# Thinning semaphore waits in the attention and cross-attention phases, re-basing the column-max counter, and peeling one trip of the quantised FFN vector loop

A Trainium2 kernel in raw Bass, reviewed for correctness before it was run.

## The reference

~~~python
import numpy as np
import jax
import jax.numpy as jnp
def _softmax(x, axis=-1):
    return jax.nn.softmax(x, axis=axis)
def _gelu(x):
    return jax.nn.gelu(x, approximate=True)
def _silu(x):
    return jax.nn.silu(x)
def _sigmoid(x):
    return jax.nn.sigmoid(x)
def _layernorm(x, axis=-1, eps=1e-05):
    m = jnp.mean(x, axis=axis, keepdims=True)
    v = jnp.var(x, axis=axis, keepdims=True)
    return (x - m) / jnp.sqrt(v + eps)
def _scatter_add(tgt, idx, src, axis=0):
    return tgt.at[idx].add(src)
def _segment_sum(src, seg, n):
    return jax.ops.segment_sum(src, seg, n)
kernel_name = 'mk_decoder_preln_d1_seqx_r4_664bbf'
def setup_inputs(seed: int=0):
    np.random.seed(seed)
    _w = jnp.asarray
    def _rec_inputs():
        import jax
        import jax.numpy as jnp
        _rk = jax.random.key(seed)
        x = 0.0001212 + 1 * jax.random.normal(jax.random.fold_in(_rk, 1), (32, 128, 1024), jnp.float32)
        _lenS = 128 - jax.random.randint(jax.random.fold_in(_rk, 7), (32,), 0, max(1, 128 // 4) + 1, jnp.int32)
        _lenS2 = 128 - jax.random.randint(jax.random.fold_in(_rk, 8), (32,), 0, max(1, 128 // 4) + 1, jnp.int32)
        _ctx_4096P = jax.random.normal(jax.random.fold_in(_rk, 11), (32, 16, 1024), jnp.float32)
        _ctx_4096c = jax.random.dirichlet(jax.random.fold_in(_rk, 511), 0.3 * jnp.ones((16,), jnp.float32), (32, 128))
        _ctx_4096t = jnp.einsum('bsk,bkd->bsd', _ctx_4096c, _ctx_4096P)
        _ctx_4096t = _ctx_4096t * jax.lax.rsqrt(jnp.mean(jnp.square(_ctx_4096t)) + 1e-12) * 0.953939
        ctx_4096 = -0.000125008 + 0.999885 * (_ctx_4096t + 0.3 * jax.random.normal(jax.random.fold_in(_rk, 611), (32, 128, 1024), jnp.float32))
        return (x, ctx_4096)
    x, ctx_4096 = _rec_inputs()
    def _L0_attn_setup():
        import jax, jax.numpy as jnp
        import numpy as np
        HEADS = 32
        key = jax.random.key(seed)
        ks = jax.random.split(key, 5)
        H = 1024
        B, S = (2, 512)
        w_scale = 1.0 / np.sqrt(H)
        return {'x': jax.random.normal(ks[0], (B, S, H), dtype=jnp.float32), 'attn_qkvw': jax.random.normal(ks[1], (H, 3 * H), dtype=jnp.float32) * w_scale, 'attn_qkvb': jax.random.normal(ks[2], (3 * H,), dtype=jnp.float32) * 0.02, 'attn_ow': jax.random.normal(ks[3], (H, H), dtype=jnp.float32) * w_scale, 'attn_ob': jax.random.normal(ks[4], (H,), dtype=jnp.float32) * 0.02}
    _L0_attn_all = _L0_attn_setup()
    _L0_attn_in = {k: v for k, v in _L0_attn_all.items() if k in ('attn_qkvw', 'attn_qkvb', 'attn_ow', 'attn_ob')}
    del _L0_attn_all
    def _L0_xattn_setup():
        import jax, jax.numpy as jnp
        import numpy as np
        N, C, S = (16, 128, 1024)
        rng = jax.random.key(seed)
        k1, k2, k3 = jax.random.split(rng, 3)
        return {'key': jax.random.normal(k1, (N, C, S), dtype=jnp.float32), 'value': jax.random.normal(k2, (N, C, S), dtype=jnp.float32), 'query': jax.random.normal(k3, (N, C, S), dtype=jnp.float32)}
    _L0_xattn_all = _L0_xattn_setup()
    _L0_xattn_in = {k: v for k, v in _L0_xattn_all.items() if k in ()}
    del _L0_xattn_all
    def _L0_ffn_setup():
        import jax, jax.numpy as jnp
        import numpy as np
        THRESHOLD = 6.0
        N_OUTLIER_COLS = 16
        def _quantize_weight_rowwise(w):
            scb = jnp.max(jnp.abs(w), axis=1)
            cb = jnp.round(w * (127.0 / jnp.maximum(scb, 1e-08))[:, None])
            cb = jnp.clip(cb, -127.0, 127.0).astype(jnp.int8)
            return (cb, scb)
        key = jax.random.key(seed)
        kx, kw, kb, kc = jax.random.split(key, 4)
        B, S, D, O = (2, 512, 1024, 1024)
        x = jax.random.normal(kx, (B, S, D), dtype=jnp.float32)
        cols = jax.random.choice(kc, D, shape=(N_OUTLIER_COLS,), replace=False)
        x = x.at[:, :, cols].multiply(4.0)
        weight = jax.random.normal(kw, (O, D), dtype=jnp.float32) * 0.02
        bias = jax.random.normal(kb, (O,), dtype=jnp.float32) * 0.01
        return {'x': x, 'weight': weight, 'bias': bias}
    _L0_ffn_all = _L0_ffn_setup()
    _L0_ffn_in = {k: v for k, v in _L0_ffn_all.items() if k in ('weight', 'bias')}
    del _L0_ffn_all
    return {'x': x, 'ctx_4096': ctx_4096, 'L0_attn_attn_qkvw': _L0_attn_in['attn_qkvw'], 'L0_attn_attn_qkvb': _L0_attn_in['attn_qkvb'], 'L0_attn_attn_ow': _L0_attn_in['attn_ow'], 'L0_attn_attn_ob': _L0_attn_in['attn_ob'], 'L0_ffn_weight': _L0_ffn_in['weight'], 'L0_ffn_bias': _L0_ffn_in['bias']}
def reference(x, ctx_4096, L0_attn_attn_qkvw, L0_attn_attn_qkvb, L0_attn_attn_ow, L0_attn_attn_ob, L0_ffn_weight, L0_ffn_bias):
    import jax
    import jax.numpy as jnp
    def _L0_attn_ref(x, attn_qkvw, attn_qkvb, attn_ow, attn_ob):
        import jax, jax.numpy as jnp
        import numpy as np
        HEADS = 32
        B, S, H = x.shape
        hd = H // HEADS
        scale = 1.0 / np.sqrt(hd)
        qkv = x @ attn_qkvw + attn_qkvb
        qkv = qkv.reshape(B, S, 3, HEADS, hd)
        q = jnp.transpose(qkv[:, :, 0], (0, 2, 1, 3))
        k = jnp.transpose(qkv[:, :, 1], (0, 2, 1, 3))
        v = jnp.transpose(qkv[:, :, 2], (0, 2, 1, 3))
        scores = jnp.einsum('bhqd,bhkd->bhqk', q, k) * scale
        probs = jax.nn.softmax(scores, axis=-1)
        ctx = jnp.einsum('bhqk,bhkd->bhqd', probs, v)
        ctx = jnp.transpose(ctx, (0, 2, 1, 3)).reshape(B, S, H)
        return ctx @ attn_ow + attn_ob
    def _L0_xattn_ref(key, value, query):
        import jax, jax.numpy as jnp
        import numpy as np
        N, C, S = (16, 128, 1024)
        KC = key.shape[1]
        sim = jnp.einsum('ncs,nds->ncd', key, query) * KC ** (-0.5)
        sim = jax.nn.softmax(sim, axis=1)
        context = jnp.einsum('ncd,nds->ncs', sim, value)
        return context
    def _L0_ffn_ref(x, weight, bias):
        import jax, jax.numpy as jnp
        import numpy as np
        THRESHOLD = 6.0
        N_OUTLIER_COLS = 16
        def _quantize_weight_rowwise(w):
            scb = jnp.max(jnp.abs(w), axis=1)
            cb = jnp.round(w * (127.0 / jnp.maximum(scb, 1e-08))[:, None])
            cb = jnp.clip(cb, -127.0, 127.0).astype(jnp.int8)
            return (cb, scb)
        CB, SCB = _quantize_weight_rowwise(weight)
        B, S, D = x.shape
        xf = x.reshape(-1, D)
        outlier = jnp.any(jnp.abs(xf) > THRESHOLD, axis=0)
        x_int = jnp.where(outlier[None, :], 0.0, xf)
        x_out = jnp.where(outlier[None, :], xf, 0.0)
        row_absmax = jnp.maximum(jnp.max(jnp.abs(x_int), axis=1), 1e-08)
        Cx = jnp.round(x_int * (127.0 / row_absmax)[:, None]).astype(jnp.int8)
        acc = jnp.matmul(Cx.astype(jnp.int32), CB.T.astype(jnp.int32))
        out_i8 = acc.astype(jnp.float32) * (row_absmax[:, None] / 127.0) * (SCB[None, :] / 127.0)
        W_deq_T = CB.T.astype(jnp.float32) * (SCB / 127.0)[None, :]
        out = out_i8 + jnp.matmul(x_out, W_deq_T) + bias[None, :]
        return out.reshape(B, S, -1)
    x = x + _L0_attn_ref(_layernorm(x, axis=-1), L0_attn_attn_qkvw, L0_attn_attn_qkvb, L0_attn_attn_ow, L0_attn_attn_ob)
    x = x + _L0_xattn_ref(ctx_4096, ctx_4096, _layernorm(x, axis=-1))
    x = x + _L0_ffn_ref(_layernorm(x, axis=-1), L0_ffn_weight, L0_ffn_bias)
    return x
_drawn_inputs = setup_inputs
def setup_inputs(seed=0):
    import zlib
    import numpy as np
    out = dict(_drawn_inputs(seed))
    spreads = {}
    factors = {'L0_ffn_bias': 8.0}
    for name, (base, spread) in spreads.items():
        noise = np.random.default_rng([zlib.crc32(name.encode()), seed]).standard_normal(out[name].shape)
        drawn = base * np.exp(spread * noise) if base else spread * noise
        out[name] = jnp.asarray(drawn.astype(out[name].dtype))
    for name, factor in factors.items():
        out[name] = (out[name] * factor).astype(out[name].dtype)
    return out
~~~

## The kernel before

This version passed the check below.

Parts that the change does not touch are left out, as marked.

~~~python
from contextlib import ExitStack
import concourse.bass as bass
from concourse import mybir
F32 = mybir.dt.float32
F16 = mybir.dt.float16
I32 = mybir.dt.int32
ALU = mybir.AluOpType
ACT = mybir.ActivationFunctionType
AX = mybir.AxisListType
ABSMAX = bass.bass_isa.ReduceOp.absmax
P = 128
NBATCH, S, H = 32, 128, 1024
HEADS = 32
HD = H // HEADS
KT = H // P
GB = 2
NG = NBATCH // GB
GT = GB * S
QUADS = HEADS // 4
CW = 256
NC_QKV = 3 * H // CW
V_CHUNK = 2 * H // CW
HI, LO = 0, 1
PRODUCTS = ((HI, HI), (LO, HI), (HI, LO))
LN_EPS = 1e-5
XN_SCALE = 64.0
TOP = 2.0 ** 14
TINY = 2.0 ** -60
RSQRT_SEED = float(0x5F3759DF)
EXPONENT_BITS = 0x7F800000
ATT_SCALE = float(HD) ** -0.5
OUTLIER = 6.0
STACK = 3 * HD
STACK_INC = 4 * 16
SLOTS = 4 + QUADS
# ... lines 36 to 56 left out
RSQRT_STEPS = 11
def phase1(nc, sb, pb, sem, dram, shared):
# ... lines 59 to 124 left out
    pT_evac = sem("pT_evac")
    pv_ready = sem("pv_ready")
    ctx_hi = sem("ctx_hi")
    ctx_lo = sem("ctx_lo")
    ctx_out = sem("ctx_out")
    order = list(range(V_CHUNK, NC_QKV)) + [c for i in range(4) for c in (i, 4 + i)]
    at = {c: n for n, c in enumerate(order)}
# ... lines 132 to 181 left out
    def sp_ctx(sp, g):
# ... lines 183 to 186 left out
        for b in range(GB):
            sp.dma_start(ctx_d[bass.ds(g * GB + b, 1)].rearrange("a p c k s -> p (a c) k s"),
                         cT[:, b, :, :, :]).then_inc(ctx_out, 16)
    def sync(sp):
        sp_x(sp, 0)
        sp_chunk(sp, 0)
        with nc.allow_non_contiguous_dma(reason="3072 biases, once"):
            sp.dma_start(bcol[:, :], b_d.rearrange("(j p) -> p j", p=P)).then_inc(bias_in, 16)
        sp.dma_start(vbias[:, :], b_d[2 * H:3 * H].rearrange("(a n) -> a n", a=1).to_broadcast([P, H])
# ... lines 196 to 201 left out
        group(0, 0, first=True)
        with sp.Fori(0, NG // 2 - 1) as i:
            group(2 * i + 1, 1)
            group(2 * i + 2, 0)
        group(NG - 1, 1, last=True)
        sp_ctx(sp, NG - 1)
        sp.wait_ge(ctx_out, 32 * NG)
        settle(sp, shared)
    def gpsimd(po):
# ... lines 211 to 217 left out
        def slot(g, par, s, first):
            if first and s in late:
                chunk(at[late[s]])
            if s_quad(g, s, first):
                gq, j = s_quad(g, s, first)
                po.wait_ge(recip_done, 8 * gq + j + 1)
                for b in range(GB):
                    nc.gpsimd.tensor_tensor(
# ... lines 226 to 228 left out
        for n in range(early):
            chunk(n)
        for s in range(SLOTS):
            slot(0, 0, s, True)
        with po.Fori(0, NG // 2 - 1) as i:
            for s in range(SLOTS):
                slot(2 * i + 1, 1, s, False)
            for s in range(SLOTS):
                slot(2 * i + 2, 0, s, False)
        for s in range(SLOTS):
            slot(NG - 1, 1, s, False)
        for s in range(2):
            slot(NG, 0, s, False)
    def scalar(ac):
        def chunk(n):
            c = order[n]
            ac.wait_ge(w_scaled, n + 1)
            nc.scalar.activation(w[:, HI, :, c * CW:(c + 1) * CW], stage[:, n % 2, :, :], ACT.Copy,
                                 scale=wsc[:, 0, c:c + 1]).then_inc(w_hi, 1)
        def normalise(g):
            ac.wait_ge(ln_coef, g + 1)
            for b in range(GB):
                nc.scalar.activation(xg[:, b, :], xg[:, b, :], ACT.Identity, scale=nwt[:, 2, b:b + 1],
                                     bias=nwt[:, 3, b:b + 1]).then_inc(xn_ready, 1)
        def xt_hi(g, par, kt):
            ac.wait_ge(xT_tr, 8 * g + kt + 1)
            nc.scalar.activation(xT[par][:, HI, kt, :], xT_ps[:, :], ACT.Copy).then_inc(xT_hi, 1)
        def slot(g, par, s, first, last, tail=False):
            if c_quad(g, s, first):
                gq, j = c_quad(g, s, first)
                ac.wait_ge(pv_ready, 8 * gq + j + 1)
                wait(ac, ctx_out, 32 * gq)
                nc.scalar.activation(cT[:, :, HI, j, :], pv_ps[:, :, :], ACT.Copy, scale=vsc[:, 2:3]
                                     ).then_inc(ctx_hi, 1)
            if s_quad(g, s, first):
                gq, j = s_quad(g, s, first)
                for b in range(GB):
                    unit = 16 * gq + 2 * j + b
                    ac.wait_ge(negm_ready, unit + 1)
                    wait(ac, pT_ready, unit - 4 + 1)
                    for h in range(4):
                        ins = nc.scalar.activation(
                            probs[:, j % 2, b, h, :], sc_ps[b][:, h, :], ACT.Exp,
                            bias=negm[:, j % 2, b, h:h + 1], scale=escale[:, 0, j // 2:j // 2 + 1],
                            accum_out=sums[:, j % 2, b, h:h + 1])
                    ins.then_inc(exp_done, 1)
            if tail:
                return
            if s == 3 and not last:
                normalise(g + 1)
            if s >= 4:
                j = s - 4
                def evac(n):
                    ac.wait_ge(acc_ready, 20 * g + 4 + 2 * j + n + 1)
                    wait(ac, qk_split, 32 * g + 4 * (j - 1) + 2 * n + 2)
                    jj = n * KT + j
                    c = jj // 2
                    nc.scalar.activation(qk32[:, n, :], acc[n][:, 0:GT], ACT.Identity,
                                         scale=wsc[:, 5, c:c + 1], bias=bscaled[:, jj:jj + 1]
                                         ).then_inc(qk_evac, 1)
                evac(0)
                if not last:
                    wait(ac, acc_ready, 20 * g)
# ... lines 292 to 300 left out
        for s in range(SLOTS):
            slot(0, 0, s, True, False)
        with ac.Fori(0, NG // 2 - 1) as i:
            for s in range(SLOTS):
                slot(2 * i + 1, 1, s, False, False)
# ... lines 306 to 311 left out
    def vector(ve):
# ... lines 313 to 375 left out
        def slot(g, par, s, first, last, tail=False):
            if first and s in late:
                chunk_max(at[late[s]])
            if c_quad(g, s, first):
                gq, j = c_quad(g, s, first)
                ve.wait_ge(ctx_hi, 8 * gq + j + 1)
                v.scalar_tensor_tensor(out=cT[:, :, LO, j, :], in0=pv_ps[:, :, :], scalar=vsc[:, 2:3],
                                       in1=cT[:, :, HI, j, :], op0=ALU.mult, op1=ALU.subtract
                                       ).then_inc(ctx_lo, 1)
            if s_quad(g, s, first):
                gq, j = s_quad(g, s, first)
                for b in range(GB):
                    unit = 16 * gq + 2 * j + b
                    ve.wait_ge(scores_ready, unit + 1)
                    v.tensor_reduce(mx[:, j % 2, b, :], sc_ps[b][:, :, :], AX.X, ALU.max).then_inc(max_done, 1)
# ... lines 391 to 396 left out
                if s == 3:
                    ln_coefs(g + 1)
            if s_quad(g, s, first):
                gq, j = s_quad(g, s, first)
                ve.wait_ge(exp_done, 16 * gq + 2 * j + 2)
                v.reciprocal(rsum[:, j % 2, :, :], sums[:, j % 2, :, :]).then_inc(recip_done, 1)
            def split(n):
                j = s - 4
                ve.wait_ge(qk_evac, 16 * g + 2 * j + n + 1)
                wait(ve, bounce_out[n], 32 * (8 * g + j))
                v.tensor_copy(qks[:, n, HI, :], qk32[:, n, :]).then_inc(qk_split, 1)
                ve.wait_ge(qk_split, 32 * g + 4 * j + 2 * n + 1)
                v.tensor_tensor(qks[:, n, LO, :], qk32[:, n, :], qks[:, n, HI, :], ALU.subtract
                                ).then_inc(qk_split, 1)
            if s >= 4 and not tail:
                split(0)
            if t_quad(g, s, first):
                gq, j = t_quad(g, s, first)
                wait(ve, pv_ready, 8 * gq + j)
                for b in range(GB):
                    ve.wait_ge(pT_ready, 16 * gq + 2 * j + b + 1)
                    v.tensor_copy(pT[:, b, :, :], pT_ps[b][:, :, :]).then_inc(pT_evac, 1)
            if tail:
                return
            if s >= 4:
                if not last:
                    xt_lo(g + 1, 1 - par, s - 4)
                split(1)
            else:
                b, half = s % 2, s // 2
                ve.wait_ge(acc_ready, 20 * g + s + 1)
                wait(ve, pv_ready, 8 * (g - 1))
                for i in range(2):
                    c = V_CHUNK + 2 * half + i
                    cols = slice(half * 512 + i * CW, half * 512 + (i + 1) * CW)
                    ins = v.scalar_tensor_tensor(out=vv[par][:, b, cols], in0=acc[s % 2][:, i * CW:(i + 1) * CW],
                                                 scalar=wsc[:, 2, c:c + 1], in1=vbias[:, cols],
                                                 op0=ALU.mult, op1=ALU.add)
                ins.then_inc(v_evac, 1)
            if first and s in late:
                chunk(at[late[s]])
        ve.wait_ge(bias_in, 32)
        v.tensor_reduce(bmax[:, 0, :], bcol[:, :].rearrange("p (c j) -> p c j", j=2), AX.X, ALU.max, apply_absolute_value=True
                        ).then_inc(b_absmax, 1)
        for b in range(GB):
            ln_batch(0, b)
        ln_coefs(0)
        chunk_max(0)
        for kt in range(KT):
            xt_lo(0, 0, kt)
        for n in range(early):
            if n + 1 < early:
                chunk_max(n + 1)
            chunk(n)
        for s in range(SLOTS):
            slot(0, 0, s, True, False)
        with ve.Fori(0, NG // 2 - 1) as i:
            for s in range(SLOTS):
                slot(2 * i + 1, 1, s, False, False)
            for s in range(SLOTS):
                slot(2 * i + 2, 0, s, False, False)
        for s in range(SLOTS):
            slot(NG - 1, 1, s, False, True)
        for s in range(4):
            slot(NG, 0, s, False, True, tail=True)
    def tensor(pe):
# ... lines 463 to 501 left out
        def slot(g, par, s, first, last, tail=False):
            if s_quad(g, s, first):
                gq, j = s_quad(g, s, first)
                pe.wait_ge(stack_in[j % 4], STACK_INC * (2 * gq + j // 4 + 1))
                for b in range(GB):
                    wait(pe, exp_done, 16 * gq + 2 * j + b - 1)
                    tok = slice(b * S, (b + 1) * S)
                    for h in range(4):
# ... lines 510 to 517 left out
            if t_quad(g, s, first):
                gq, j = t_quad(g, s, first)
                for b in range(GB):
                    pe.wait_ge(norm_done, 16 * gq + 2 * j + b + 1)
                    wait(pe, pT_evac, 16 * gq + 2 * j + b - 1)
                    for h in range(4):
                        ins = t.transpose(pT_ps[b][:, h, :], probs[:, j % 2, b, h, :], ident[:, :])
# ... lines 525 to 529 left out
            if t_quad(g, s, first):
                gq, j = t_quad(g, s, first)
                pq = par if s >= 7 else 1 - par
                wait(pe, ctx_lo, 8 * gq + j)
                pe.wait_ge(v_evac, 4 * gq + 4)
                for b in range(GB):
                    pe.wait_ge(pT_evac, 16 * gq + 2 * j + b + 1)
                    for h in range(4):
                        head = 4 * j + h
                        ins = t.matmul(pv_ps[h * HD:(h + 1) * HD, b, :], vv[pq][:, b, head * HD:(head + 1) * HD],
                                       pT[:, b, h, :], start=True, stop=True, skip_group_check=True)
                ins.then_inc(pv_ready, 1)
        pe.wait_ge(shared["consts_ready"], shared["consts_n"])
        for kt in range(KT):
            transpose_x(0, kt)
        for s in range(SLOTS):
            slot(0, 0, s, True, False)
        with pe.Fori(0, NG // 2 - 1) as i:
            for s in range(SLOTS):
                slot(2 * i + 1, 1, s, False, False)
# ... lines 550 to 556 left out
def phase2(nc, sb, pb, sem, dram, shared):
# ... lines 558 to 560 left out
    wo = sb("wo", [P, 2, KT, H], F16)
    stage = x2[:, NBATCH - KT:, :]
    cin = [sb(f"ctxT_in{i}", [P, 2, KT, S], F16) for i in range(2)]
    xin = [sb(f"x_in{i}", [P, H], F32) for i in range(2)]
# ... lines 565 to 568 left out
    obias = sb("o_bias", [P, H], F32)
    colsq = shared["colsq"]
    probs = [sb(f"xprobs{i}", [P, S], F32) for i in range(2)]
    omax = sb("wo_max", [P, 6], F32)
# ... lines 573 to 583 left out
    wo_absmax = sem("wo_absmax")
    wo_allmax = sem("wo_allmax")
    wo_steps = sem("wo_steps")
    wo_scaled = sem("wo_scaled")
    wo_hi = sem("wo_hi")
    wo_lo = sem("wo_lo")
    cin_in = [sem(f"ctxT_loaded{i}") for i in range(2)]
    x_in = [sem(f"x_loaded{i}") for i in range(2)]
    c4_in = [sem(f"c4_loaded{i}") for i in range(2)]
    xb_ready = sem("x_plus_bias")
    a_ready = sem("oproj_ready")
    x1_done = sem("x1_done")
    st2_done = sem("ln2_stats_done")
    ln2_steps = sem("ln2_steps")
    coef2 = sem("ln2_coef")
    xn2_ready = sem("xn2_ready")
    t_ready = [sem(f"trans_ready{i}") for i in range(2)]
    t_evac = [sem(f"trans_evac{i}") for i in range(2)]
    c_ready = sem("sim_ready")
    max_steps = sem("sim_max_steps")
    negm_ready = sem("sim_negm")
    exp_done = sem("sim_exp")
    recip_done = sem("sim_recip")
    pn_ready = sem("sim_probs")
    d_ready = sem("context_ready")
    x2_done = sem("x2_done")
    st3_done = sem("ln3_stats_done")
    ln3_steps = sem("ln3_steps")
    coef3_ready = sem("ln3_coef")
    sq_ready = sem("squares_ready")
    colmax = sem("colmax_done")
    shared["phase2_done"] = (colmax, NBATCH)
    def bounds(n, i, par):
        if not isinstance(n, int):
            return True, True, True
        return n < NBATCH, 1 <= n <= NBATCH, n >= 2
    def rounds(eng, body):
        for n in (0, 1):
            body(n, n // 2, n % 2)
        with eng.Fori(1, NBATCH // 2) as i:
            body(2 * i, i, 0)
            body(2 * i + 1, i, 1)
        for n in (NBATCH, NBATCH + 1):
            body(n, n // 2, n % 2)
    def prev(i, par):
        return i if par else i - 1
    def sync(sp):
        entered(sp)
        sp.dma_start(stage, wo_d.rearrange("(k p) n -> p k n", p=P)).then_inc(wo_in, 16)
        sp.dma_start(obias[:, :], ob_d.rearrange("(a n) -> a n", a=1).to_broadcast([P, H])).then_inc(ob_in, 16)
        def load_cin(n, i, par):
            wait(sp, a_ready, 2 * n - 2)
            settle(sp, shared)
            sp.dma_start(cin[par][:, :, :, :], ctx_d[bass.ds(n, 1)].rearrange("a p c k s -> p (a c) k s")
                         ).then_inc(cin_in[par], 16)
        def body(n, i, par):
            is0, is1, is2 = bounds(n, i, par)
            if not is0:
                return
            if not (isinstance(n, int) and n == 0):
                load_cin(n, i, par)
            wait(sp, x1_done, 2 * n - 2)
            settle(sp, shared)
# ... lines 647 to 649 left out
            sp.dma_start(c4[par][:, :], c4_d[bass.ds(n, 1)].rearrange("a s h -> s (a h)")).then_inc(c4_in[par], 16)
        load_cin(0, 0, 0)
        rounds(sp, body)
    def gpsimd(po):
        entered(po)
        po.wait_ge(wo_absmax, 1)
        nc.gpsimd.partition_all_reduce(omax[:, 1:2], omax[:, 0:1], P, ABSMAX).then_inc(wo_allmax, 1)
        po.wait_ge(ob_in, 16)
        def body(n, i, par):
            if not bounds(n, i, par)[0]:
                return
            po.wait_ge(x_in[par], 16 * i + 16)
            nc.gpsimd.tensor_tensor(xin[par][:, :], xin[par][:, :], obias[:, :], ALU.add).then_inc(xb_ready, 1)
        rounds(po, body)
    def scalar(ac):
        entered(ac)
        ac.wait_ge(wo_scaled, 1)
        for kt in range(KT):
            nc.scalar.activation(wo[:, HI, kt, :], stage[:, kt, :], ACT.Copy, scale=omax[:, 3:4]).then_inc(wo_hi, 1)
        def evac(n, par, use, dst):
            ac.wait_ge(t_ready[0], 2 * n - 1 + use)
            wait(ac, c_ready, n - 1)
            nc.scalar.activation(dst[:, 0:4, :], t_ps[0][:, :, :], ACT.Copy).then_inc(t_evac[0], 1)
        def body(n, i, par):
            is0, is1, is2 = bounds(n, i, par)
            if is2:
                ac.wait_ge(negm_ready, n - 1)
                nc.scalar.activation(probs[par][:, :], c_ps[:, :], ACT.Exp, bias=sm[:, 1:2], scale=float(P) ** -0.5,
                                     accum_out=sm[:, 2:3]).then_inc(exp_done, 1)
            if is1:
                ac.wait_ge(coef2, n)
                wait(ac, colmax, n - 2)
                settle(ac, shared)
                nc.scalar.activation(row[:, :], x2[:, n - 1, :], ACT.Identity, scale=nw2[:, 3:4],
                                     bias=nw2[:, 4:5]).then_inc(xn2_ready, 1)
                evac(n, par, 0, xT)
            if is2:
                ac.wait_ge(coef3_ready, n - 1)
                if is1:
                    ac.wait_ge(t_ready[0], 2 * n - 1)
                    ac.wait_ge(t_ready[1], 2 * n - 1)
                settle(ac, shared)
                nc.scalar.activation(row[:, :], x2[:, n - 2, :], ACT.Square, scale=nw3[:, 3:4],
                                     bias=nw3[:, 4:5]).then_inc(sq_ready, 1)
            if is1:
                evac(n, par, 1, c4T)
        rounds(ac, body)
    def vector(ve):
        v = nc.vector
        entered(ve)
        step = Steps(ve, wo_steps)
        step(v.memset(colsq[:, :], 0.0))
        ve.wait_ge(wo_in, 16)
        v.tensor_reduce(omax[:, 0:1], stage, AX.XY, ALU.max, apply_absolute_value=True).then_inc(wo_absmax, 1)
        ve.wait_ge(wo_allmax, 1)
        step(v.tensor_scalar(omax[:, 2:3], omax[:, 1:2], TINY, None, ALU.max))
        step(v.tensor_scalar(omax[:, 2:3].bitcast(I32), omax[:, 2:3].bitcast(I32), EXPONENT_BITS, None,
                             ALU.bitwise_and))
        step(v.reciprocal(omax[:, 5:6], omax[:, 2:3]))
        v.tensor_scalar(omax[:, 3:4], omax[:, 5:6], TOP, None, ALU.mult).then_inc(wo_scaled, 1)
        step(v.tensor_scalar(omax[:, 4:5], omax[:, 2:3], shared["ctx_unscale"][:, 0:1], 1.0 / TOP,
                             ALU.mult, ALU.mult))
        for kt in range(KT):
            ve.wait_ge(wo_hi, kt + 1)
            v.scalar_tensor_tensor(out=wo[:, LO, kt, :], in0=stage[:, kt, :], scalar=omax[:, 3:4],
                                   in1=wo[:, HI, kt, :], op0=ALU.mult, op1=ALU.subtract).then_inc(wo_lo, 1)
        def x1_half(m, par, half):
            cols = slice(half * 512, half * 512 + 512)
            ve.wait_ge(a_ready, 2 * m + half + 1)
            if half == 0:
                ve.wait_ge(xb_ready, m + 1)
                ve.wait_ge(wo_lo, KT)
            v.scalar_tensor_tensor(out=x2[:, m, cols], in0=a_ps[half][:, :], scalar=omax[:, 4:5],
                                   in1=xin[par][:, cols], op0=ALU.mult, op1=ALU.add).then_inc(x1_done, 1)
            ve.wait_ge(x1_done, 2 * m + half + 1)
            settle(ve, shared)
            v.bn_stats(st2[:, half, :], x2[:, m, cols]).then_inc(st2_done, 1)
        coef_ops = 1 + RSQRT_STEPS
        def coefs(m, st, stats, nw, done):
            settle(ve, shared)
            st(v.bn_aggr(nw[:, 0:2], stats[:, :, :].rearrange("p a c -> p (a c)")))
            rsqrt_newton(v, st, nw[:, 1:2], nw[:, 2:3], nw[:, 3:4], nw[:, 5:6], st)
            v.scalar_tensor_tensor(out=nw[:, 4:5], in0=nw[:, 0:1], scalar=-1.0, in1=nw[:, 3:4],
# ... lines 733 to 738 left out
        def body(n, i, par):
            is0, is1, is2 = bounds(n, i, par)
            if is2:
                ve.wait_ge(c_ready, n - 1)
                v.tensor_reduce(sm[:, 0:1], c_ps[:, :], AX.X, ALU.max).then_inc(max_steps, 1)
                ve.wait_ge(max_steps, n - 1)
                v.tensor_scalar(sm[:, 1:2], sm[:, 0:1], -float(P) ** -0.5, None, ALU.mult).then_inc(negm_ready, 1)
            if is1:
                x1_half(n - 1, 1 - par, 1)
                ve.wait_ge(st2_done, 2 * n)
                wait(ve, xn2_ready, n - 1)
                coefs(n - 1, Steps(ve, ln2_steps, coef_ops * (n - 1)), st2, nw2, coef2)
            if is2:
                ve.wait_ge(exp_done, n - 1)
                v.reciprocal(sm[:, 3:4], sm[:, 2:3]).then_inc(recip_done, 1)
                ve.wait_ge(recip_done, n - 1)
                v.tensor_scalar(probs[par][:, :], probs[par][:, :], sm[:, 3:4], None, ALU.mult).then_inc(pn_ready, 1)
            if is0:
                x1_half(n, par, 0)
            if is2:
                ve.wait_ge(d_ready, n - 1)
                for half in range(2):
                    cols = slice(half * 512, half * 512 + 512)
                    v.tensor_tensor(x2[:, n - 2, cols], d_ps[half][:, :], x2[:, n - 2, cols], ALU.add
                                    ).then_inc(x2_done, 1)
                for half in range(2):
                    ve.wait_ge(x2_done, 2 * (n - 2) + half + 1)
                    settle(ve, shared)
                    v.bn_stats(st3[:, half, :], x2[:, n - 2, half * 512:half * 512 + 512]).then_inc(st3_done, 1)
            if is1:
                evac(n, 0, xT)
            if is2:
                ve.wait_ge(st3_done, 2 * (n - 1))
                wait(ve, sq_ready, n - 2)
                coefs(n - 2, Steps(ve, ln3_steps, (coef_ops + 1) * (n - 2)), st3, nw3, coef3_ready)
                ve.wait_ge(coef3_ready, n - 1)
                v.tensor_copy(coef3[:, n - 2, :], nw3[:, 3:5]).then_inc(ln3_steps, 1)
            if is1:
                evac(n, 1, c4T)
            if is2:
                ve.wait_ge(sq_ready, n - 1)
                wait(ve, colmax, n - 2)
                v.tensor_tensor(colsq[:, :], colsq[:, :], row[:, :], ALU.max).then_inc(colmax, 1)
        rounds(ve, body)
    def tensor(pe):
        t = nc.tensor
        entered(pe)
        def project(n, par, half, kts):
            for kt in kts:
                if isinstance(n, int) and n == 0 and half == 0:
                    pe.wait_ge(wo_lo, kt + 1)
                for xp, wp in PRODUCTS:
                    ins = t.matmul(a_ps[half][:, :], cin[par][:, xp, kt, :], wo[:, wp, kt, half * 512:half * 512 + 512],
                                   start=(kt == 0 and xp == wp), stop=(kt == KT - 1 and wp == LO))
            return ins
        def transposes(n, src, use):
            for bank in range(2):
                wait(pe, t_evac[bank], 2 * (n - 1) + use)
                for k in range(4):
                    kt = 4 * bank + k
                    ins = t.transpose(t_ps[bank][:, k, :], src[:, kt * P:(kt + 1) * P], ident[:, :])
                ins.then_inc(t_ready[bank], 1)
        def body(n, i, par):
            is0, is1, is2 = bounds(n, i, par)
            if is0:
                pe.wait_ge(cin_in[par], 16 * i + 16)
                wait(pe, x1_done, 2 * n - 1)
                project(n, par, 0, range(KT)).then_inc(a_ready, 1)
            if is2:
                pe.wait_ge(pn_ready, n - 1)
                wait(pe, x2_done, 2 * (n - 2))
                for half in range(2):
                    ins = t.matmul(d_ps[half][:, :], probs[par][:, :], c4[par][:, half * 512:half * 512 + 512],
                                   start=True, stop=True)
                ins.then_inc(d_ready, 1)
            if is1:
                pe.wait_ge(xn2_ready, n)
                transposes(n, row, 0)
            if is0:
                wait(pe, x1_done, 2 * n)
                project(n, par, 1, range(4))
            if is1:
                pe.wait_ge(c4_in[1 - par], 16 * (prev(i, par)) + 16)
                transposes(n, c4[1 - par], 1)
            if is0:
                project(n, par, 1, range(4, KT)).then_inc(a_ready, 1)
            if is1:
                for bank in range(2):
                    pe.wait_ge(t_evac[bank], 2 * n)
                wait(pe, exp_done, n - 1)
                for kt in range(KT):
                    ins = t.matmul(c_ps[:, :], xT[:, kt, :], c4T[:, kt, :], start=(kt == 0), stop=(kt == KT - 1))
                ins.then_inc(c_ready, 1)
        rounds(pe, body)
    return {"sync": sync, "gpsimd": gpsimd, "scalar": scalar, "vector": vector, "tensor": tensor}
ROUND = 1.5 * 2.0 ** 23
def phase3(nc, sb, pb, sem, dram, shared):
    fw_d, fb_d, out_d = dram["fw"], dram["fb"], dram["out"]
    ident, x2, coef3, colsq = shared["ident"], shared["x2"], shared["coef3"], shared["colsq"]
    cbT = sb("cbT", [P, KT, H], F16)
    ident16 = sb("ident16", [P, P], F16)
    ones = sb("ones", [P, P], F32)
# ... lines 841 to 889 left out
    f_mm = sem("fix_product")
    done2, n2 = shared["phase2_done"]
    def pairs(eng, body, lead=0):
        with eng.Fori(0, NBATCH // 2) as i:
            body(2 * i, i, 0)
            body(2 * i + 1, i, 1)
    def outliers_only(eng, body):
        eng.wait_ge(flag_ready, 1)
        found = eng.value_load(flag_i[0:1, 0:1])
        with eng.If(found > 0):
            with eng.Fori(0, NBATCH) as n:
                body(n)
    def sync(sp):
# ... lines 903 to 914 left out
        for par in range(2):
            sp.wait_ge(out_done[par], 16 * (NBATCH // 2))
        def fix(n):
            sp.dma_start(ob[0][:, :], out_d[bass.ds(n, 1)].rearrange("a s h -> s (a h)")).then_inc(o_in, 16)
# ... lines 919 to 924 left out
    def gpsimd(po):
# ... lines 926 to 936 left out
        body(1, 0, 1)
        with po.Fori(1, NBATCH // 2) as i:
            body(2 * i, i, 0)
            body(2 * i + 1, i, 1)
    def scalar(ac):
# ... lines 942 to 961 left out
        body(1, 0, 1)
        with ac.Fori(1, NBATCH // 2 - 1) as i:
            body(2 * i, i, 0)
            body(2 * i + 1, i, 1)
        body(NBATCH - 2, 0, 0)
        body(NBATCH - 1, 0, 1, last=True)
        def fix(n):
            settle(ac, shared)
# ... lines 970 to 976 left out
    def vector(ve):
# ... lines 978 to 1008 left out
        step(v.tensor_scalar(incol[:, 1, :], incol[:, 0, :], OUTLIER ** 2, None, ALU.is_le))
        spread(incol[:, 1, :], inrow, KT)
        ve.wait_ge(bc_evac, 4)
        step(v.tensor_reduce(flag[:, 0:1], inrow[:, :], AX.X, ALU.min))
        step(v.tensor_scalar(flag[:, 1:2], flag[:, 0:1], -1.0, 1.0, ALU.mult, ALU.add))
        v.tensor_copy(flag_i[:, :], flag[:, 1:2]).then_inc(flag_ready, 1)
        def quantise(n, par):
            ve.wait_ge(xn3_ready, n + 1)
            wait(ve, cx_ready, n)
            v.tensor_tensor(xi[:, :], xn[par][:, :], inrow[:, :], ALU.mult).then_inc(xint_ready, 1)
            ve.wait_ge(xint_ready, n + 1)
            st = Steps(ve, rm_steps, 5 * n)
            st(v.tensor_reduce(rm[:, par, 0:1], xi[:, :], AX.X, ALU.max, apply_absolute_value=True))
            st(v.tensor_scalar(rm[:, par, 1:2], rm[:, par, 0:1], 1e-8, None, ALU.max))
            st(v.reciprocal(rm[:, par, 2:3], rm[:, par, 1:2]))
            st(v.tensor_scalar(rm[:, par, 2:3], rm[:, par, 2:3], 127.0, None, ALU.mult))
            st(v.tensor_scalar(rm[:, par, 3:4], rm[:, par, 1:2], 1.0 / 127.0, None, ALU.mult))
            v.tensor_scalar(xi[:, :], xi[:, :], rm[:, par, 2:3], ROUND, ALU.mult, ALU.add).then_inc(c_magic, 1)
        def result(n, i, par):
            ve.wait_ge(m_ready, n + 1)
            wait(ve, out_done[par], 16 * i)
            for half in range(2):
                cols = slice(half * 512, half * 512 + 512)
                v.scalar_tensor_tensor(out=ob[par][:, cols], in0=m_ps[par][half][:, :], scalar=rm[:, par, 3:4],
                                       in1=scbrow[:, cols], op0=ALU.mult, op1=ALU.mult).then_inc(m_evac, 1)
            ve.wait_ge(m_evac, 2 * n + 2)
            ve.wait_ge(xb_ready, n + 1)
            v.tensor_tensor(ob[par][:, :], ob[par][:, :], xb[par][:, :], ALU.add).then_inc(out_ready, 1)
        quantise(0, 0)
        quantise(1, 1)
        result(0, 0, 0)
        with ve.Fori(1, NBATCH // 2) as i:
            quantise(2 * i, 0)
            result(2 * i - 1, i - 1, 1)
            quantise(2 * i + 1, 1)
            result(2 * i, i, 0)
        result(NBATCH - 1, NBATCH // 2 - 1, 1)
        def fix(n):
            st = Steps(ve, f_steps, 6 * n)
            ve.wait_ge(f_xn, n + 1)
            st(v.tensor_tensor(xi[:, :], xn[0][:, :], inrow[:, :], ALU.mult))
            st(v.tensor_tensor(xi[:, :], xn[0][:, :], xi[:, :], ALU.subtract))
            st(v.tensor_scalar(cx[0][:, :], xi[:, :], XN_SCALE, None, ALU.mult))
            st(v.scalar_tensor_tensor(out=cx[1][:, :], in0=xi[:, :], scalar=XN_SCALE, in1=cx[0][:, :],
                                      op0=ALU.mult, op1=ALU.subtract))
            ve.wait_ge(f_mm, n + 1)
            for half in range(2):
                cols = slice(half * 512, half * 512 + 512)
                ins = v.scalar_tensor_tensor(out=xb[0][:, cols], in0=m_ps[0][half][:, :], scalar=1.0 / XN_SCALE,
                                             in1=scbrow[:, cols], op0=ALU.mult, op1=ALU.mult)
            st(ins)
            ve.wait_ge(o_in, 16 * n + 16)
            st(v.tensor_tensor(ob[0][:, :], ob[0][:, :], xb[0][:, :], ALU.add))
        outliers_only(ve, fix)
    def tensor(pe):
        t = nc.tensor
        pe.wait_ge(done2, n2)
        pe.wait_ge(consts3, 3)
        for ot in range(KT):
            pe.wait_ge(cb_ready, ot + 1)
            if ot >= 2:
                pe.wait_ge(cbT_evac, ot - 1)
            for kt in range(KT):
                ins = t.transpose(t_ps[ot % 2][:, kt, :], cb[ot % 2][:, kt * P:(kt + 1) * P], ident16[:, :])
            ins.then_inc(cbT_tr, 1)
        def spread(base):
            for k in range(KT):
                pe.wait_ge(diag_ready, base + k + 1)
# ... lines 1077 to 1080 left out
        for half in range(2):
            for k in range(4):
                kt = 4 * half + k
                ins = t.transpose(b_ps[half][:, k, :], colsq[:, kt * P:(kt + 1) * P], ident[:, :])
            ins.then_inc(col_tr, 1)
        spread(KT)
# ... lines 1087 to 1100 left out
        body(1, 0, 1)
        with pe.Fori(1, NBATCH // 2) as i:
            body(2 * i, i, 0)
            body(2 * i + 1, i, 1)
# ... lines 1105 to 1120 left out
def decoder_layer(nc, dram):
    with ExitStack() as whole:
        def maker(ctx):
            return (lambda name, shape, dt: ctx.enter_context(nc.sbuf_tensor(name, shape, dt)),
                    lambda name, shape, dt: ctx.enter_context(nc.psum_tensor(name, shape, dt)),
                    lambda name: whole.enter_context(nc.semaphore(name)))
# ... lines 1127 to 1129 left out
        shared = {
            "ident": sb("ident", [P, P], F32),
            "ctx_unscale": sb("ctx_unscale", [P, 1], F32),
            "coef3": sb("ln3_coefs", [P, NBATCH, 2], F32),
            "consts_ready": consts_ready, "consts_n": 2,
            "settled": sem("settled"),
            "entered2": lambda eng: eng.wait_ge(phase1_done, 1),
        }
        with ExitStack() as part:
            one = phase1(nc, *maker(part)[:2], sem, dram, shared)
        shared["x2"] = sb("x2", [P, NBATCH, H], F32)
        shared["colsq"] = sb("col_squares", [P, H], F32)
        with ExitStack() as part:
            two = phase2(nc, *maker(part)[:2], sem, dram, shared)
        with ExitStack() as part:
            three = phase3(nc, *maker(part)[:2], sem, dram, shared)
        block = whole.enter_context(nc.Block())
        @block.sync
        def _(sp):
            one["sync"](sp)
            sp.sem_inc(phase1_done, 1)
            two["sync"](sp)
            three["sync"](sp)
        @block.gpsimd
        def _(po):
# ... lines 1155 to 1159 left out
            one["gpsimd"](po)
            two["gpsimd"](po)
            three["gpsimd"](po)
        @block.scalar
        def _(ac):
            one["scalar"](ac)
            two["scalar"](ac)
            three["scalar"](ac)
        @block.vector
        def _(ve):
            one["vector"](ve)
            two["vector"](ve)
            three["vector"](ve)
        @block.tensor
        def _(pe):
            one["tensor"](pe)
            two["tensor"](pe)
            three["tensor"](pe)
_INS = {"x": "x", "ctx": "ctx_4096", "qkvw": "L0_attn_attn_qkvw", "qkvb": "L0_attn_attn_qkvb",
        "ow": "L0_attn_attn_ow", "ob": "L0_attn_attn_ob", "fw": "L0_ffn_weight", "fb": "L0_ffn_bias"}
def build(nc):
    shapes = {"x": (NBATCH, S, H), "ctx": (NBATCH, S, H), "qkvw": (H, 3 * H), "qkvb": (3 * H,),
              "ow": (H, H), "ob": (H,), "fw": (H, H), "fb": (H,)}
    dram = {k: nc.dram_tensor(f"in_{k}", s, F32, kind="ExternalInput").ap() for k, s in shapes.items()}
    dram["out"] = nc.dram_tensor("out", (NBATCH, S, H), F32, kind="ExternalOutput").ap()
    dram["attn_ctx"] = nc.dram_tensor("attn_ctx", (NBATCH, P, 2, KT, S), F16, kind="Internal").ap()
    dram["qk_bounce"] = nc.dram_tensor("qk_bounce", (4, 2, 2, HD, 4, GT), F16, kind="Internal").ap()
    decoder_layer(nc, dram)
def kernel(**inputs):
    import numpy as np
    import concourse.bacc as bacc
    from concourse.bass_utils import run_bass_kernel_spmd
    nc = bacc.Bacc("TRN2", target_bir_lowering=False, num_devices=1)
# ... lines 1193 to 1196 left out
~~~

## The change

The edit drops waits whose ordering already follows from another wait on the same engine or from a semaphore raised later by the same producer. The zeroing of `colsq` now counts as the first increment of `colmax`, so one counter covers both the memset and the running maximum, and the end-of-phase threshold rises by one. In phase 3 the vector loop body becomes a function, its first trip is emitted with constants, and the loop starts at 2. The arithmetic stays the same.

~~~diff
--- before.py
+++ after.py
@@ -256,9 +256,10 @@
         def slot(g, par, s, first, last, tail=False):
             if c_quad(g, s, first):
                 gq, j = c_quad(g, s, first)
                 ac.wait_ge(pv_ready, 8 * gq + j + 1)
-                wait(ac, ctx_out, 32 * gq)
+                if j == 0:
+                    wait(ac, ctx_out, 32 * gq)
                 nc.scalar.activation(cT[:, :, HI, j, :], pv_ps[:, :, :], ACT.Copy, scale=vsc[:, 2:3]
                                      ).then_inc(ctx_hi, 1)
             if s_quad(g, s, first):
                 gq, j = s_quad(g, s, first)
@@ -424,9 +425,8 @@
                 split(1)
             else:
                 b, half = s % 2, s // 2
                 ve.wait_ge(acc_ready, 20 * g + s + 1)
-                wait(ve, pv_ready, 8 * (g - 1))
                 for i in range(2):
                     c = V_CHUNK + 2 * half + i
                     cols = slice(half * 512 + i * CW, half * 512 + (i + 1) * CW)
                     ins = v.scalar_tensor_tensor(out=vv[par][:, b, cols], in0=acc[s % 2][:, i * CW:(i + 1) * CW],
@@ -611,9 +611,9 @@
     ln3_steps = sem("ln3_steps")
     coef3_ready = sem("ln3_coef")
     sq_ready = sem("squares_ready")
     colmax = sem("colmax_done")
-    shared["phase2_done"] = (colmax, NBATCH)
+    shared["phase2_done"] = (colmax, NBATCH + 1)
     def bounds(n, i, par):
         if not isinstance(n, int):
             return True, True, True
         return n < NBATCH, 1 <= n <= NBATCH, n >= 2
@@ -677,9 +677,8 @@
                 nc.scalar.activation(probs[par][:, :], c_ps[:, :], ACT.Exp, bias=sm[:, 1:2], scale=float(P) ** -0.5,
                                      accum_out=sm[:, 2:3]).then_inc(exp_done, 1)
             if is1:
                 ac.wait_ge(coef2, n)
-                wait(ac, colmax, n - 2)
                 settle(ac, shared)
                 nc.scalar.activation(row[:, :], x2[:, n - 1, :], ACT.Identity, scale=nw2[:, 3:4],
                                      bias=nw2[:, 4:5]).then_inc(xn2_ready, 1)
                 evac(n, par, 0, xT)
@@ -697,9 +696,9 @@
     def vector(ve):
         v = nc.vector
         entered(ve)
         step = Steps(ve, wo_steps)
-        step(v.memset(colsq[:, :], 0.0))
+        v.memset(colsq[:, :], 0.0).then_inc(colmax, 1)
         ve.wait_ge(wo_in, 16)
         v.tensor_reduce(omax[:, 0:1], stage, AX.XY, ALU.max, apply_absolute_value=True).then_inc(wo_absmax, 1)
         ve.wait_ge(wo_allmax, 1)
         step(v.tensor_scalar(omax[:, 2:3], omax[:, 1:2], TINY, None, ALU.max))
@@ -768,17 +767,16 @@
             if is1:
                 evac(n, 0, xT)
             if is2:
                 ve.wait_ge(st3_done, 2 * (n - 1))
-                wait(ve, sq_ready, n - 2)
                 coefs(n - 2, Steps(ve, ln3_steps, (coef_ops + 1) * (n - 2)), st3, nw3, coef3_ready)
                 ve.wait_ge(coef3_ready, n - 1)
                 v.tensor_copy(coef3[:, n - 2, :], nw3[:, 3:5]).then_inc(ln3_steps, 1)
             if is1:
                 evac(n, 1, c4T)
             if is2:
                 ve.wait_ge(sq_ready, n - 1)
-                wait(ve, colmax, n - 2)
+                ve.wait_ge(colmax, n - 1)
                 v.tensor_tensor(colsq[:, :], colsq[:, :], row[:, :], ALU.max).then_inc(colmax, 1)
         rounds(ve, body)
     def tensor(pe):
         t = nc.tensor
@@ -805,9 +803,8 @@
                 wait(pe, x1_done, 2 * n - 1)
                 project(n, par, 0, range(KT)).then_inc(a_ready, 1)
             if is2:
                 pe.wait_ge(pn_ready, n - 1)
-                wait(pe, x2_done, 2 * (n - 2))
                 for half in range(2):
                     ins = t.matmul(d_ps[half][:, :], probs[par][:, :], c4[par][:, half * 512:half * 512 + 512],
                                    start=True, stop=True)
                 ins.then_inc(d_ready, 1)
@@ -1036,13 +1033,16 @@
             v.tensor_tensor(ob[par][:, :], ob[par][:, :], xb[par][:, :], ALU.add).then_inc(out_ready, 1)
         quantise(0, 0)
         quantise(1, 1)
         result(0, 0, 0)
-        with ve.Fori(1, NBATCH // 2) as i:
+        def two(i):
             quantise(2 * i, 0)
             result(2 * i - 1, i - 1, 1)
             quantise(2 * i + 1, 1)
             result(2 * i, i, 0)
+        two(1)
+        with ve.Fori(2, NBATCH // 2) as i:
+            two(i)
         result(NBATCH - 1, NBATCH // 2 - 1, 1)
         def fix(n):
             st = Steps(ve, f_steps, 6 * n)
             ve.wait_ge(f_xn, n + 1)
~~~

## The check

The check is the build for the chip, then a run in the instruction-level simulator with its race detector on. The run must end, and the outputs must be finite and agree with the reference within bounds. The ways it can end:

A. it passes
B. a data race: two accesses to the same memory (SBUF, PSUM or DRAM) that nothing orders, a PSUM bank conflict among them
C. a semaphore race: a wait that different increments can meet, or an increment or clear that is not ordered with a wait and can change what the wait sees
D. deadlock or hang: instructions wait on each other for ever, whether the build finds the cycle, the simulator stops, or the run times out
E. NaN or inf turns up in an output or on the way
F. wrong values: finite, but they differ from the reference by more than the check allows
G. a read of memory that was never written or still holds another tile's data, or an access out of bounds
H. the build refuses the kernel: no space, an operand or instruction that the hardware rules do not allow, or a check of the builder such as low-precision accumulation
I. the chip stops the program with an error

## The review, before the run

Each removed wait is safe only if another edge still orders the same two accesses.

**`row`, phase 2 (least trusted).** ScalarE writes xn2 into `row` in body n. VectorE read `row` in body n-1 in the `colsq` max. The direct `wait(ac, colmax, n - 2)` is gone.
- What remains is `ac.wait_ge(coef2, n)`. The n-th `coef2` increment comes from `coefs(n - 1, …)` in vector body n, after the max that ends body n-1.
- This relies on a later VectorE completion covering earlier VectorE instructions. The old kernel already relied on that in body NBATCH+1. There `is1` is false, and the Square into `row` was held off the previous max by `coef3_ready`.
- `ins.then_inc(v_evac, 1)` on the second of two writes relies on the same rule.
- Inside one body, Square still waits for both `t_ready` counters, so the transposes have finished reading `row`.

**`nw3`.** VectorE rewrites it in body n, and ScalarE's Square read it in body n-1. The dropped wait was `sq_ready >= n-2`. Vector body n-1 already executed `ve.wait_ge(sq_ready, n - 1)` with its own n, which is the same number. For n = 2 there is no earlier reader.

**`d_ps`.** PE overwrites it in body n, and VectorE read it in body n-1. `pe.wait_ge(pn_ready, n - 1)` remains. That increment is issued in vector body n, after both `x2` adds of body n-1. VectorE also waited on `x2_done` itself before `bn_stats`. Both the banks and `probs[par]` are therefore ordered.

**`colsq` and `colmax`.** The Trainium skill (VectorE: DVE Perf Modes) says a same-engine read after write needs a semaphore, so the memset must still be waited for.
- Before the max in body n, increments are 1 + (n-2) = n-1, and the new wait asks for n-1.
- n = 2 waits for 1, which is the memset. n = 33 waits for 32.
- The total is 33, and `phase2_done` is `NBATCH + 1` = 33, so phase 3 neither starts early nor hangs.
- All increments come from VectorE, so no wait can be met by a foreign increment.
- `Steps(ve, wo_steps)` loses one call, and no shown code on another engine waits on `wo_steps`.

**`vv[par]`, phase 1.** VectorE writes group g, and the last readers are PE's group g-2 products, complete at `pv_ready` = 8(g-1).
- `pq = par if s >= 7 else 1 - par` and the four-slot vector tail imply that `c_quad` finishes group g-2 by slot 3 of group g-1.
- There VectorE waits for `ctx_hi` = 8(g-1), which ScalarE raises only after `pv_ready` reaches that count.
- In slot 0 of group g, the `t_quad` wait on `pv_ready` asks for more than 8(g-1) anyway.
- Groups 0 and 1 write fresh buffers.

**`cT`.** ScalarE now waits for `ctx_out >= 32*gq` only at j = 0.
- Two DMAs of 16 make 32 per group. j is a Python integer, and j = 0 is the first quad of every group in ScalarE order, so j = 1..7 follow the wait.
- VectorE's LO half waits for `ctx_hi`, behind the same edge.
- The next `ctx_out` increments follow the whole group, so they stay ordered with the wait.

**Phase 3 peel.** `two(1)` emits quantise(2), result(1), quantise(3), result(2), and the loop runs i = 2..15.
- This is the old sequence. The `rm_steps` bases stay 5n.
- `result(1, 0, 1)` needs `out_done` 0. `result(2, 1, 0)` needs 16, from the store of batch 0.
- The loop belongs to VectorE alone, and other engines already have different trip ranges. The local name `two` does not collide with the one in `decoder_layer`.

**Remaining checks.** The only added or raised waits are on `colmax`, and all are reachable, so no deadlock appears. Shapes, dtypes, allocation and PSUM layout are untouched. Numerics do not change. `settle` still precedes the same instructions. Helper bodies are not shown, which leaves a small residue of doubt.

A 0.92, B 0.03, C 0.015, D 0.01, E 0.003, F 0.01, G 0.005, H 0.006, I 0.001.

Forecast: A.

## The result

The version passed the check.

## Which parts matter

Each of these was run through the same check:

- the change without its part at lines 260 to 260 (from `wait(ac, ctx_out, 32 * gq)`) of the kernel before: passed the check
- the change without its part at lines 681 to 701 (from `wait(ac, colmax, n - 2)`) of the kernel before: deadlocked ("DeadlockException: Deadlock detected! / simulate(): machine quiescent with 20 timeline(s) still parked — deadlock: /   core 0 I-1260: parked on SemWait { wait: SyncWait { sync_type: semaphore, id: 154, ant_name: Some("x_loaded0"), wait_mode: sem_ge_reg, wait_value: None, wait_reg: Some("Pool_tmp_1257") }, receive_overhead_ns: 35 }")
- the change without its part at lines 780 to 809 (from `wait(ve, colmax, n - 2)`) of the kernel before: passed the check

## Why

The whole change passed. Read from the code, each wait it drops follows from another wait that is still there; for `vv` this also needs an omitted helper. The counts below come from printed lines.

**`colsq` and `colmax`.** `v.memset(colsq[:, :], 0.0).then_inc(colmax, 1)` is the first increment. Bodies n = 2 to 33 each add one, for a total of 33, which equals the new `(colmax, NBATCH + 1)`. Before the max of body n the count is 1 + (n-2) = n-1, which is what `ve.wait_ge(colmax, n - 1)` asks for.

The run that left out lines 681 to 701 put the memset back on `wo_steps` and kept the raised wait. In code order on VectorE, body 2 first reaches `ve.wait_ge(colmax, n - 1)`, which asks for 1. The next line holds the only remaining `.then_inc(colmax, 1)`. VectorE therefore waits for an increment it issues only afterwards.

The deadlock message names `x_loaded0`, which is downstream. By then `x1_done` stands at 5, with two each from batches 0 and 1 and one from batch 2. SP would need 6 at n = 4 (`wait(sp, x1_done, 2 * n - 2)`), and it already stops at n = 3 (`wait(sp, d_ready, n - 1)`), so batch 4's load does not come and GpSimd parks. That run also restored `wait(ac, colmax, n - 2)`, so it does not test that deletion.

The run that left out lines 780 to 809 kept the old `wait(ve, colmax, n - 2)` and `wait(pe, x2_done, 2 * (n - 2))`, and passed. At n = 2 that wait asks for 0, so it does not wait for the memset, and at later n it does not ask for the max of body n-1. Waits on later VectorE completions before that point, such as `ve.wait_ge(x1_done, 2 * m + half + 1)`, evidently sufficed for the detector. The raise to n-1 is exact but was not needed to pass.

**`row`.** ScalarE overwrites it after `ac.wait_ge(coef2, n)`. VectorE raises the n-th `coef2` in body n, after the max that ended body n-1. Moving `coefs` ahead of that max would remove the cover by `coef2`, though not that by `negm_ready` (not run).

**`d_ps`.** The dropped value is 2(n-2). VectorE body n-1 itself waits for `x2_done` up to 2(n-3)+2 = 2(n-2), before body n raises `pn_ready` to n-1. PE still waits for that.

**`nw3`.** VectorE body n-1 already executed `ve.wait_ge(sq_ready, n - 1)` with its own n, which is the dropped n-2.

**`cT`.** Quad 0 comes first, so its wait covers quads 1 to 7 on ScalarE. VectorE's LO half follows through `ctx_hi`. Restoring the wait for every quad also passed. Testing any quad later than 0 would leave earlier ones without this wait (not run).

**`vv`.** PE's last reads of group g-2 end at `pv_ready` = 8(g-1). The `ctx_hi` wait for quad 7 of that group, 8(g-2)+8, implies it, if the omitted `c_quad` places that quad before group g. The `t_quad` wait points the same way.

**Phase 3.** `two(1)` followed by i = 2 to 15 is the old order.

No run isolates the dropped `vv`, `row` or `sq_ready` waits, the threshold 33 or the peel. Those rest on the whole change passing and on the counts above. The bodies of `wait`, `settle` and the quad helpers are not printed.

## On a chip

Nothing shown ran on a chip. The deleted `row` wait now leans on a later VectorE completion covering an earlier VectorE instruction; the Trainium skill (PSUM — Partial Sum Buffer) calls that queue strict FIFO, but no page measures this exact pair. The `colsq` chain leans on this less, because the code keeps an explicit `colmax` wait for every max.

## The review in hindsight

The forecast was right. The deciding step was to look, for each deleted wait, for another wait that already implies its value. "VectorE also waited on `x2_done` itself before `bn_stats`" and the `sq_ready` match close two of them exactly.

The `colmax` recount (n-1 before the max, 33 in all, threshold 33) was the place with real risk. The run without lines 681 to 701 deadlocks, as that count predicts: the wait for 1 at n = 2 finds no increment, though the tool message shown names only a downstream wait.

One step was right but named only one of the covers. The review said "the memset must still be waited for" and treated the new `colmax` wait as what does it. The run that kept `wait(ve, colmax, n - 2)` passed, although at n = 2 that asks for 0. Other VectorE waits placed between the memset and the first max evidently cover it for the detector, so the memset is still waited for. This does not touch the forecast.

The place named least trustworthy, `row`, was argued from `coef2` and from the old body NBATCH+1. No run isolates it.

## What to carry to other kernels

When a counter gains a new first increment, move every wait and every end threshold on it together, and count the first trip. Here a raised wait without its new increment deadlocked, and the tool message shown named a wait on another engine. When a wait is deleted, look for a remaining wait whose producer comes later in the same engine's order, compare the numbers, and check that this producer completes in order. The Trainium skill (DMA: Bandwidth & Descriptors) says that DMAs from one issuing engine do not, so a later DMA's semaphore need not cover an earlier DMA: a later k = 1 DMA's says nothing about an earlier k = 16 DMA's other 15 engines. A wait that a passing version lacks, and that can be restored without changing the outcome, was redundant for that run in the simulator, which says nothing about other waits removed in the same edit.
